# A change to a kernel

A Trainium2 kernel in raw Bass. Each change is traced through the code before it is run; then its result is given, and at the end why.

## The inputs

From the reference program:

~~~python
kernel_name = 'mk_conv_preact_d4_conv_nhwc256_r4_734199'
~~~

The reference program's inputs, by name, type and shape:

~~~text
x: float32 [8, 32, 32, 64]
L0_conv_wg: float32 [3, 3, 64]
L0_conv_wg1: float32 [3, 3, 64]
L0_conv_g_gamma: float32 [64]
L0_conv_g_beta: float32 [64]
L0_conv_g_mean: float32 [64]
L0_conv_g_var: float32 [64]
L0_conv_g1_gamma: float32 [64]
L0_conv_g1_beta: float32 [64]
L0_conv_g1_mean: float32 [64]
L0_conv_g1_var: float32 [64]
L0_conv_out_gamma: float32 [64]
L0_conv_out_beta: float32 [64]
L0_conv_out_mean: float32 [64]
L0_conv_out_var: float32 [64]
L1_conv_kernel: float32 [3, 3, 64, 64]
L1_conv_bias: float32 [64]
L2_conv_ln_g: float32 [64]
L2_conv_ln_b: float32 [64]
L2_conv_in_proj_w: float32 [256, 64]
L2_conv_conv_w: float32 [128, 4]
L2_conv_conv_b: float32 [128]
L2_conv_x_proj_w: float32 [36, 128]
L2_conv_dt_proj_w: float32 [128, 4]
L2_conv_dt_proj_b: float32 [128]
L2_conv_A_log: float32 [128, 16]
L2_conv_D: float32 [128]
L2_conv_out_proj_w: float32 [64, 128]
L2_conv_proj_w: float32 [64, 64]
L2_conv_proj_b: float32 [64]
L2_conv_skip_scale: float32 [1]
~~~

## The kernel

This version passes the check below. Parts that the changes do not touch are left out, as marked.

~~~python
import concourse.bass as bass
from concourse import mybir
from contextlib import ExitStack
fp32 = mybir.dt.float32
bf16 = mybir.dt.bfloat16
ALU = mybir.AluOpType
ACT = mybir.ActivationFunctionType
AX = mybir.AxisListType
B, H, W, C = 8, 32, 32, 64
PAIRS = B // 2
HALVES = PAIRS // 2
L = H * W
P = 128
BLK = L // P
HB = 16
BANK = 512
D_STATE = 16
STEPS = 5
OFF_PE = 3
# ... lines 20 to 33 left out
def fused_blocks(nc, x, vec, mats, conv_w, in_w, xbc_w, xdt_w, dtp_w, out_w, proj_w, out):
    ctx = ExitStack()
    with ctx:
# ... lines 37 to 39 left out
        def S(name):
            if name not in sems:
                sems[name] = ctx.enter_context(nc.semaphore("s_" + name))
            return sems[name]
        xres = [sb(f"xres{k}", L) for k in range(2)]
        vecs = sb("vecs", NVEC + 32)
        mat = sb("mat", len(MAT) * P)
        convw = sb("convw", 9 * P)
        inw = sb("inw", 4 * C)
        xbcw = sb("xbcw", 96)
        dtw = sb("dtw", P)
# ... lines 51 to 54 left out
        skipI = sb("skipI", P)
        diagD = sb("diagD", P)
# ... lines 57 to 59 left out
        diag = sb("diag", 18 * P)
        sel = ctx.enter_context(nc.sbuf_tensor("sel", [96, 32 * P], bf16))
        def mt(name):
            return mat[:, M[name] * P:(M[name] + 1) * P]
# ... lines 64 to 66 left out
        PS = [ctx.enter_context(nc.psum_tensor(f"ps{i}", [P, 2 * BANK], fp32)) for i in range(4)]
        ROWS34 = (H + 2) * W
        stage0 = [("fz", FRAME), ("fr", FRAME), ("hw", H * (W + 2)), ("X", ROWS34), ("Y", ROWS34)]
        stage0 += [(n, L) for n in ["XY", "sden", "R", "Dc", "Kx", "Ky", "g", "g1", "G", "G1", "Pmx", "Pmy", "P0", "Pe", "Sc"]]
        later = [("cfz", FRAME), ("X2", L), ("XNC", L), ("SZ", 2 * L), ("DL", 2 * L), ("DU", 2 * L), ("XS", 2 * L), ("BCS", L)]
        later += [(n, L) for n in ["W0", "W1", "W2", "W3", "W4", "W5", "R1"]] + [("HI", L // 2)]
        arena_cols = max(sum(n for _, n in stage0), sum(n for _, n in later))
        A, D = [], []
        for k in range(2):
            arena = sb(f"arena{k}", arena_cols)
            for parts, table in [(A, stage0), (D, later)]:
# ... lines 78 to 82 left out
            for t, names in [(A[k], [("st", 12), ("ag", 8), ("gn", 4), ("m", 16), ("v", 16), ("r", 16)])]:
# ... lines 84 to 89 left out
            for name, w in [("N2", 0), ("XC", 1), ("SQ", 2), ("XN", 3), ("XI", 0), ("V1", 1), ("N3", 0), ("T1", 1),
                            ("A2", 2), ("T2", 3), ("X3", 4), ("OT", 5)]:
                d[name] = d[f"W{w}"]
        UU = [D[0]["W4"], D[0]["W5"], D[1]["W4"], D[1]["W5"]]
        DA, DB, HS = [[D[0][f"W{2 * m + q}"] for q in range(2)] for m in range(3)]
        CB, HC = [[D[1][f"W{2 * m + q}"] for q in range(2)] for m in range(2)]
        block = ctx.enter_context(nc.Block())
        def img(t):
            return t[:, 0:L].rearrange("p (h w) -> p h w", h=H)
        def frm(t):
            return t[:, 0:FRAME].rearrange("p (h w) -> p h w", h=H + 2)
        def wrapped(t):
            return t[:, :].rearrange("p (h w) -> p h w", h=H)
        def blk(t, k):
            return t[:, k * P:(k + 1) * P]
        def half(t, n):
            return t[:, n * BANK:(n + 1) * BANK]
        N2 = D_STATE // 2
        def two_images(j, name):
            return D[j % 2][name][:, (j // 2) * L:(j // 2) * L + L]
# ... lines 110 to 114 left out
        def sobel_sums(eng, tt, k, h):
            fr, sob = frm(A[k]["fr"]), S(f"a{k}_sob")
            eng.wait_ge(S(f"a{k}_fri"), 4 * h + 4)
            tt(A[k]["X"].rearrange("p (h w) -> p h w", w=W), fr[:, :, 0:32], fr[:, :, 2:34], ALU.add).then_inc(sob, 1)
            tt(A[k]["Y"].rearrange("p (h w) -> p h w", w=W), fr[:, :, 2:34], fr[:, :, 0:32], ALU.subtract).then_inc(sob, 1)
# ... lines 120 to 122 left out
        def _(sp):
# ... lines 124 to 127 left out
            for dst, src in [(convw, conv_w), (inw, in_w), (xbcw, xbc_w), (xdtw, xdt_w), (dtpw, dtp_w),
                             (outw, out_w), (projw, proj_w)]:
                sp.dma_start(dst[:, :], src).then_inc(S("weights"), 16)
            with sp.Fori(0, HALVES) as h:
# ... lines 132 to 140 left out
        def _(pool):
# ... lines 142 to 146 left out
            def root(t, wait, n, done):
                pool.wait_ge(S(wait), n)
                tt(t["gn"][:, 0:1], t["gn"][:, 0:1], cpow[:, 0:1], ALU.pow).then_inc(S(done), 1)
# ... lines 150 to 152 left out
            for k in range(2):
                pool.memset(A[k]["fz"], 0.0).then_inc(S("frame_zero"), 1)
            with pool.Fori(0, HALVES) as h:
# ... lines 156 to 159 left out
                for k in range(2):
                    root(A[k], "gvar", 8 * h + k + 1, "grstd")
                sobel_sums(pool, tt, 1, h)
                for k in range(2):
                    a = A[k]
                    pool.wait_ge(S("a_XYone"), 2 * h + k + 1)
                    tt(a["XY"][:, 0:L], a["X"][:, 0:L], a["Y"][:, 0:L], ALU.mult).then_inc(S("a_XY"), 1)
                for k in range(2):
                    a = A[k]
# ... lines 169 to 173 left out
                    f_in = frm(a["fz"])[:, 1:33, 1:33]
# ... lines 175 to 179 left out
                with pool.Fori(0, STEPS) as t:
                    for k in range(2):
                        a = A[k]
                        pool.wait_ge(S(f"a{k}_h"), (STEPS + 1) * h + t + 1)
                        pool.wait_ge(S(f"mix{k}"), ONE + STEPS * h + t)
                        pool.wait_ge(S("a_Pe"), 2 * h + k + 1)
                        pool.wait_ge(S("a_Sc"), 2 * h + k + 1)
                        hc = wrapped(a["hw"])[:, :, 1:33]
                        tt(img(a["X"]), img(a["Pe"]), hc, ALU.mult).then_inc(S(f"a{k}_e"), 1)
                        pool.wait_ge(S(f"a{k}_Wc"), (STEPS + 1) * h + t + 1)
                        tt(a["G1"][:, :], a["g"][:, :], a["Sc"][:, :], ALU.add).then_inc(S(f"a{k}_U"), 1)
# ... lines 191 to 203 stand in the diff
                    pool.wait_ge(S("rx"), 4 * h + j + 1)
                    du = two_images(j, "DU")
                    tt(du, du, two_images(j, "DL"), ALU.subtract).then_inc(S("spw"), 1)
                def delta_u(j):
                    pool.wait_ge(S("delta"), 4 * h + j + 1)
                    tt(two_images(j, "DU"), two_images(j, "DL"), two_images(j, "XS"), ALU.mult).then_inc(S("du"), 1)
# ... lines 210 to 215 left out
                for j in range(4):
                    with pool.Fori(N2 * j, N2 * j + N2) as n2:
# ... lines 218 to 227 left out
                for k in range(2):
                    root(D[k], "gvar", 8 * h + 6 + k + 1, "grstd")
        @block.tensor
        def _(pe):
            mm = nc.tensor.matmul
            pe.wait_ge(S("mats"), 16)
            pe.wait_ge(S("weights"), 16 * 7)
            mm(PS[3][:, 0:P], xdtw[:, :], dtpw[:, :], start=True, stop=True).then_inc(S("dtw_ps"), 1)
            pe.wait_ge(S("dtw"), 1)
            pe.wait_ge(S("diag"), len(PE_TAPS) + 1)
            def transposes(src, dst):
                for n in range(BLK):
                    last = nc.tensor.transpose(blk(dst, n), blk(src, n), ident)
                return last
# ... lines 242 to 253 stand in the diff
                    last = mm(half(ps, n)[0:w.shape[1], :], w, half(src, n), start=True, stop=True)
                return last
            with pe.Fori(0, HALVES) as h:
                for k in range(2):
                    pe.wait_ge(S(f"loaded{k}"), 32 * h + 32)
                    transposes(D[k]["R1"], PS[2 * k]).then_inc(S("a_xT"), 1)
                for k in range(2):
                    group_mean(A[k], k, 8 * h + k + 1)
# ... lines 262 to 268 stand in the diff
                    g, ps = img(a["g"]), img(PS[2 * k])
                    for n in range(2):
                        r = slice(HB * n, HB * n + HB)
                        mm(ps[:, r, :], mt("roll_diff"), img(a["g1"])[:, r, :], start=True, stop=False)
                        mm(ps[:, r, 0:31], ident, g[:, r, 1:32], start=False, stop=False)
                        mm(ps[:, r, 31:32], ident, g[:, r, 0:1], start=False, stop=False)
                        mm(ps[:, r, 1:32], mt("neg_ident"), g[:, r, 0:31], start=False, stop=False)
                        last = mm(ps[:, r, 0:1], mt("neg_ident"), g[:, r, 31:32], start=False, stop=True)
                    last.then_inc(S("a_div"), 1)
                def rolls(k):
                    a = A[k]
                    pe.wait_ge(S("a_Pmy"), 2 * h + k + 1)
                    project(PS[2 * k + 1], mt("roll_down"), a["Pmy"]).then_inc(S("a_rollm"), 1)
                    pe.wait_ge(S("a_Ppy"), 2 * h + k + 1)
                    pe.wait_ge(S("a_Pe"), 2 * h + k + 1)
                    project(PS[2 * k], mt("roll_up"), a["R"]).then_inc(S("a_rollp"), 1)
# ... lines 285 to 292 left out
                with pe.Fori(0, STEPS) as t:
                    for k in range(2):
                        a = A[k]
                        it = STEPS * h + t
                        for name, mname, src in [("c5", "roll_up", "Pmy"), ("c6", "roll_down", "sden"), ("e", "ident", "X"), ("ab", "ident", "R")]:
                            pe.wait_ge(S(f"a{k}_{name}"), it + 1)
                            if name == "c5":
                                pe.wait_ge(S("a_Q6"), 2 * h + k + 1)
                                pe.wait_ge(S(f"a{k}_h"), (STEPS + 1) * h + t + 1)
# ... lines 302 to 343 stand in the diff
                plain(pe)
                def rows_of(j, n2, q):
                    if j > 3:
                        return
                    base, bcs = N2 * (4 * h + j), two_images(j, "BCS")
                    pe.wait_ge(S(f"dbu{q}"), ONE + base + n2)
                    for n in range(2):
                        last = mm(half(PS[q], n), sel[:, bass.ds((2 * n2 + q) * P, P)], half(bcs, n)[0:96, :], start=True, stop=True)
                    last.then_inc(S(f"bb{q}"), 1)
                    pe.wait_ge(S(f"cb{1 - q}"), ONE + base + n2 + q)
                    for n in range(2):
                        last = mm(half(PS[2], n), sel[:, bass.ds((2 * n2 + q + D_STATE) * P, P)], half(bcs, n)[0:96, :], start=True, stop=True)
                    last.then_inc(S(f"cps{q}"), 1)
                def sum_of(j, n2, q, start=False):
                    pe.wait_ge(S(f"hc{q}"), ONE + N2 * (4 * h + j) + n2 + 1)
                    for n in range(2):
                        last = mm(half(PS[3], n), ident, half(HC[q], n), start=start, stop=True, skip_group_check=True)
                    last.then_inc(S(f"sum{q}"), 1)
                def skip(k):
                    for n in range(BLK):
                        mm(blk(PS[2 * k], n), blk(D[k]["XNC"], n), skipI[:, :], start=(n % 4 == 0), stop=False, skip_group_check=True)
                def out_proj(j):
                    k, b = j % 2, j // 2
                    pe.wait_ge(S("y_read"), ONE + 4 * h + j + 1)
                    for n in range(BLK):
                        last = mm(blk(PS[2 * k], n)[:, C * b:C * b + C], blk(D[k]["SZ"], BLK * b + n), outw[:, :],
                                  start=False, stop=True, skip_group_check=True)
                    if b == 1:
                        last.then_inc(S("mo"), 1)
# ... lines 373 to 375 left out
                for j in range(4):
# ... lines 377 to 379 left out
                    for n in range(2):
                        mm(half(PS[3], n), diagD[:, :], half(two_images(j, "XS"), n), start=False, stop=True, skip_group_check=True)
# ... lines 382 to 384 left out
                    with pe.Fori(1, N2 - 2) as n2:
# ... lines 386 to 410 left out
                for k in range(2):
                    pe.wait_ge(S("v1"), 2 * h + k + 1)
                    project(PS[2 * k], projw[:, :], D[k]["V1"]).then_inc(S("proj"), 1)
# ... lines 414 to 416 left out
                for k in range(2):
                    group_mean(D[k], k, 8 * h + 6 + k + 1)
                for k in range(2):
                    pe.wait_ge(S("t1"), 2 * h + k + 1)
                    pe.wait_ge(S("gvar"), 8 * h + 6 + k + 1)
                    for n in range(BLK):
                        last = mm(blk(PS[2 * k + 1], n), blk(D[k]["T1"], n), mt("dct"), start=True, stop=True, skip_group_check=True)
                    last.then_inc(S("dct1"), 1)
# ... lines 425 to 427 left out
                for k in range(2):
                    d = D[k]
                    pe.wait_ge(S("t2"), 2 * h + k + 1)
                    for n in range(BLK):
                        if n % 4 == 0:
                            mm(half(PS[2 * k + 1], n // 4), mt("dct"), half(d["T2"], n // 4), start=True, stop=False, skip_group_check=True)
                        last = mm(blk(PS[2 * k + 1], n), blk(d["X3"], n), ident, start=False, stop=True, skip_group_check=True)
                    last.then_inc(S("final"), 1)
        @block.scalar
        def _(act):
            def av(out_, in_, func, scale=1.0, bias=0.0):
                return nc.scalar.activation(out_, in_, func, bias=bias, scale=scale)
            def gnorm(t, out_, in_, n):
                act.wait_ge(S("gshift"), n)
                return av(out_, in_, ACT.Identity, t["gn"][:, 0:1], t["gn"][:, 1:2])
            act.wait_ge(S("dtw_ps"), 1)
            av(dtw[:, :], PS[3][:, 0:P], ACT.Identity).then_inc(S("dtw"), 1)
# ... lines 445 to 448 left out
            with act.Fori(0, HALVES) as h:
                for k in range(2):
                    act.wait_ge(S("a_xT"), 2 * h + k + 1)
                    av(xres[k][:, :], PS[2 * k][:, :], ACT.Identity).then_inc(S("a_x"), 1)
                for k in range(2):
                    a = A[k]
                    act.wait_ge(S("a_x"), 2 * h + k + 1)
                    gnorm(a, frm(a["fz"])[:, 1:33, 1:33], img(xres[k]), 8 * h + k + 1).then_inc(S("a_fz"), 1)
                def frames(k):
                    a = A[k]
                    fr = frm(a["fr"])
                    gnorm(a, fr[:, 1:33, 1:33], img(xres[k]), 8 * h + k + 1).then_inc(S(f"a{k}_fri"), 1)
                    act.wait_ge(S(f"a{k}_fri"), 4 * h + 1)
                    av(fr[:, 1:33, 0:1], fr[:, 1:33, 2:3], ACT.Identity).then_inc(S(f"a{k}_fri"), 1)
                    av(fr[:, 1:33, 33:34], fr[:, 1:33, 31:32], ACT.Identity).then_inc(S(f"a{k}_fri"), 1)
                    act.wait_ge(S(f"a{k}_fri"), 4 * h + 3)
                    av(fr[:, 0:1, :], fr[:, 2:3, :], ACT.Identity)
                    av(fr[:, 33:34, :], fr[:, 31:32, :], ACT.Identity).then_inc(S(f"a{k}_fri"), 1)
                    gnorm(a, wrapped(a["hw"])[:, :, 1:33], img(xres[k]), 8 * h + k + 1).then_inc(S(f"a{k}_h"), 1)
                def first_taps(k):
                    act.wait_ge(S("a_fz"), 2 * h + k + 1)
                    for name, w in [("g1", 0), ("g", 1)]:
                        col = V_WG + 9 * (1 - w)
                        av(img(A[k][name]), frm(A[k]["fz"])[:, 0:H, 0:W], ACT.Identity, vecs[:, col:col + 1]).then_inc(S("a_tap0"), 1)
                def squares(k):
                    a = A[k]
                    act.wait_ge(S("a_sobel"), 2 * h + k + 1)
                    av(a["Dc"][:, 0:L], a["R"][:, 0:L], ACT.Square, 0.5).then_inc(S(f"a{k}_sq"), 1)
                    av(a["Kx"][:, 0:L], a["XY"][:, 0:L], ACT.Square, 0.5).then_inc(S(f"a{k}_sq"), 1)
                    act.wait_ge(S(f"a{k}_sq"), 2 * h + 2)
                    av(a["X"][:, 0:L], a["Dc"][:, 0:L], ACT.Identity, 1.0, 1.0)
                    av(a["Y"][:, 0:L], a["Kx"][:, 0:L], ACT.Identity, 1.0, 1.0).then_inc(S("a_XYone"), 1)
                def reciprocal(k):
                    a = A[k]
# ... lines 483 to 486 left out
                def relu(k, w):
                    t = A[k]["g1" if w == 0 else "g"]
# ... lines 489 to 491 left out
                def from_D(k):
                    a = A[k]
                    act.wait_ge(S("a_D"), 2 * h + k + 1)
                    act.wait_ge(S("stored"), ONE + 256 * h)
                    plain(act)
                    av(a["P0"], a["Dc"], ACT.Identity, 2.0, -1.0)
                    av(a["Sc"], a["Dc"], ACT.Identity, 2 * DT).then_inc(S("a_P0"), 1)
                frames(0)
                first_taps(0)
                frames(1)
                first_taps(1)
                squares(0)
                squares(1)
                reciprocal(0)
                relu(0, 0)
                relu(0, 1)
                reciprocal(1)
                from_D(0)
                relu(1, 0)
                from_D(1)
                relu(1, 1)
                for k in range(2):
                    a = A[k]
                    act.wait_ge(S("a_rollm"), 2 * h + k + 1)
                    act.wait_ge(S("a_Pm"), 2 * h + k + 1)
                    av(a["Kx"][:, :], PS[2 * k + 1][:, :], ACT.Identity).then_inc(S("a_Q5"), 1)
                    act.wait_ge(S("a_rollp"), 2 * h + k + 1)
                    av(a["Ky"][:, :], PS[2 * k][:, :], ACT.Identity).then_inc(S("a_Q6"), 1)
                with act.Fori(0, STEPS) as t:
                    for k in range(2):
                        hw = wrapped(A[k]["hw"])
                        act.wait_ge(S(f"a{k}_h"), (STEPS + 1) * h + t + 1)
                        av(hw[:, :, 0:1], hw[:, :, 32:33], ACT.Identity)
                        av(hw[:, :, 33:34], hw[:, :, 1:2], ACT.Identity).then_inc(S(f"a{k}_wrap"), 1)
                for k in range(2):
                    a = A[k]
                    act.wait_ge(S(f"a{k}_h"), (STEPS + 1) * h + STEPS + 1)
# ... lines 529 to 543 stand in the diff
                def first_reads(k, b):
                    d, i, cols = D[k], 4 * h + 2 * b + k, slice(b * L, b * L + L)
                    act.wait_ge(S("bc"), i + 1)
                    if b == 1:
                        act.wait_ge(S("bcs"), ONE + i - 1)
                    av(d["HI"][0:96, :], PS[2 * k + 1][0:96, :], ACT.Identity).then_inc(S("hi"), 1)
# ... lines 550 to 553 left out
                    av(two_images(j, "DL"), two_images(j, "DL"), ACT.Exp, -1.0).then_inc(S("ex"), 1)
                def ln_of(j):
                    act.wait_ge(S("sp"), 4 * h + j + 1)
                    av(UU[j], UU[j], ACT.Ln).then_inc(S("ln"), 1)
                def middle(k, b):
# ... lines 559 to 571 stand in the diff
                    middle(1, b)
                    exp_of(2 * b)
                    exp_of(2 * b + 1)
                    if b == 0:
                        ln_of(0)
# ... lines 577 to 583 left out
                def copy_c(j, n2, q):
                    act.wait_ge(S(f"cps{q}"), N2 * (4 * h + j) + n2 + 1)
                    act.wait_ge(S(f"hc{q}"), ONE + N2 * (4 * h + j) + n2)
                    av(CB[q], PS[2][:, :], ACT.Identity).then_inc(S(f"cb{q}"), 1)
# ... lines 588 to 591 left out
                for j in range(4):
                    with act.Fori(0, N2 - 1) as n2:
                        for q in range(2):
                            copy_c(j, n2, q)
                            decay(j, n2 + 1, q)
# ... lines 597 to 605 stand in the diff
                for k in range(2):
                    act.wait_ge(S("n3T"), 2 * h + k + 1)
                    av(D[k]["T1"], PS[2 * k][:, :], ACT.Identity).then_inc(S("t1"), 1)
                for k in range(2):
                    act.wait_ge(S("dct1"), 2 * h + k + 1)
                    act.wait_ge(S("gshift"), 8 * h + 6 + k + 1)
                    a2, ps = D[k]["A2"].rearrange("p (k w) -> p w k", k=H), PS[2 * k + 1][:, :].rearrange("p (w k) -> p w k", w=W)
                    av(a2[:, :, 1:H], ps[:, :, 1:H], ACT.Identity, D[k]["gn"][:, 0:1])
                    av(a2[:, :, 0:1], ps[:, :, 0:1], ACT.Identity, D[k]["gn"][:, 0:1], D[k]["gn"][:, 1:2]).then_inc(S("a2"), 1)
                for k in range(2):
                    act.wait_ge(S("a2T"), 2 * h + k + 1)
                    av(D[k]["T2"], PS[2 * k][:, :], ACT.Identity).then_inc(S("t2"), 1)
                for k in range(2):
                    act.wait_ge(S("final"), 2 * h + k + 1)
                    av(D[k]["OT"], PS[2 * k + 1][:, :], ACT.Identity).then_inc(S("ot"), 1)
        @block.vector
        def _(dve):
# ... lines 623 to 631 left out
            for n, name in enumerate(["g", "g1", "out"]):
                ts(par[:, 6 + n:7 + n], vc(name + "_var"), BN_EPS, None, ALU.add).then_inc(S("bn_var"), 1)
            dve.wait_ge(S("mats"), 16)
            for t in PE_TAPS:
                ts(blk(diag, t), ident, vecs[:, V_WG + t:V_WG + t + 1], None, ALU.mult).then_inc(S("diag"), 1)
            ts(skipI[:, :], ident, vc("skip"), None, ALU.mult)
            ts(diagD[:, :], ident, vc("m_D"), None, ALU.mult)
            nc.vector.tensor_copy(sel[:, :].rearrange("k (j m) -> k j m", m=P),
                                  vecs[0:96, NVEC:NVEC + 32].unsqueeze(2).to_broadcast([96, 32, P])).then_inc(S("diag"), 1)
# ... lines 641 to 649 left out
            def stats(src, t, h, g, k):
                step, n0 = S(f"gstep{k}"), 20 * h + 5 * g
                nc.vector.bn_stats(t["st"][:, 0:6], half(src, 0)).then_inc(step, 1)
                nc.vector.bn_stats(t["st"][:, 6:12], half(src, 1)).then_inc(step, 1)
# ... lines 654 to 657 left out
                stt(t["ag"][:, 1:2], t["ag"][:, 0:1], t["ag"][:, 0:1], t["ag"][:, 1:2], ALU.mult, ALU.add).then_inc(S("stats"), 1)
            def group_var(t, h, g, k):
                step, n0, n = S(f"gstep{k}"), 20 * h + 5 * g + 3, 8 * h + 2 * g + k + 1
                dve.wait_ge(S("gmean"), n)
                ts(t["ag"][:, 2:4], PS[2 * k + 1][:, 0:2], 1.0, None, ALU.mult).then_inc(step, 1)
                dve.wait_ge(step, n0 + 1)
                stt(t["ag"][:, 4:5], t["ag"][:, 2:3], t["ag"][:, 2:3], t["ag"][:, 3:4], ALU.mult, ALU.subtract).then_inc(step, 1)
                dve.wait_ge(step, n0 + 2)
                ts(t["gn"][:, 0:1], t["ag"][:, 4:5], -1.0, GN_EPS, ALU.mult, ALU.add).then_inc(S("gvar"), 1)
            def group_shift(t, h, g, k):
                dve.wait_ge(S("grstd"), 8 * h + 2 * g + k + 1)
                stt(t["gn"][:, 1:2], t["ag"][:, 2:3], -(H ** 0.5) if g == 3 else -1.0, t["gn"][:, 0:1], ALU.mult, ALU.mult).then_inc(S("gshift"), 1)
            def group_norms(ts_, h, g):
                for k in range(2):
# ... lines 672 to 677 stand in the diff
                d, step, n0 = D[k], S(f"lstep{k}"), 6 * h + 3 * g
                dve.wait_ge(S(["n2T", "mo"][g]), 2 * h + k + 1)
                nc.vector.reduce_sum(d["m"][:, :], v3(PS[2 * k]), axis=AX.X).then_inc(step, 1)
                dve.wait_ge(step, n0 + 1)
                ts(d["m"][:, :], d["m"][:, :], 1.0 / C, None, ALU.mult).then_inc(step, 1)
                dve.wait_ge(step, n0 + 2)
                tt(v3(d["XC"]), v3(PS[2 * k]), d["m"][:, :].unsqueeze(2).to_broadcast([P, 16, C]), ALU.subtract).then_inc(S("xc"), 1)
            def variance(k, h, g):
                d, step, n0 = D[k], S(f"lstep{k}"), 6 * h + 3 * g
                dve.wait_ge(S("csq"), 4 * h + 2 * g + k + 1)
                nc.vector.reduce_sum(d["v"][:, :], v3(d["SQ"]), axis=AX.X).then_inc(step, 1)
                dve.wait_ge(step, n0 + 3)
                ts(d["v"][:, :], d["v"][:, :], 1.0 / C, LN_EPS, ALU.mult, ALU.add).then_inc(S("lvar"), 1)
            def normalize(k, h, g):
                d = D[k]
                dve.wait_ge(S("lrstd"), 4 * h + 2 * g + k + 1)
                tt(v3(d["XN"]), v3(d["XC"]), d["r"][:, :].unsqueeze(2).to_broadcast([P, 16, C]), ALU.mult).then_inc(S(["xn", "xn2"][g]), 1)
            with dve.Fori(0, HALVES) as h:
                for k in range(2):
                    dve.wait_ge(S("a_x"), 2 * h + k + 1)
                    stats(xres[k], A[k], h, 0, k)
                group_norms(A, h, 0)
                def sobel(k):
                    a = A[k]
                    fr = frm(a["fr"])
                    X = a["X"].rearrange("p (h w) -> p h w", w=W)
                    Y = a["Y"].rearrange("p (h w) -> p h w", w=W)
# ... lines 705 to 708 left out
                    stt(X, fr[:, :, 1:33], 2.0, X, ALU.mult, ALU.add).then_inc(sob, 1)
                    dve.wait_ge(sob, 4 * h + 3)
                    tt(img(a["XY"]), Y[:, 0:32, :], Y[:, 2:34, :], ALU.add).then_inc(sob, 1)
                    tt(img(a["R"]), X[:, 2:34, :], X[:, 0:32, :], ALU.subtract)
                    dve.wait_ge(sob, 4 * h + 4)
                    stt(img(a["XY"]), Y[:, 1:33, :], 2.0, img(a["XY"]), ALU.mult, ALU.add).then_inc(S("a_sobel"), 1)
                def taps(k, w):
                    t = img(A[k]["g1" if w == 0 else "g"])
                    i = 4 * h + 2 * k + w
                    dve.wait_ge(S("a_tap0"), i + 1)
                    for tap in range(1, OFF_PE):
                        if tap > 1:
                            dve.wait_ge(S("a_tap"), (OFF_PE - 1) * i + tap - 1)
                        col = V_WG + 9 * (1 - w) + tap
                        stt(t, frm(A[k]["fz"])[:, 0:H, tap:tap + W], vecs[:, col:col + 1], t, ALU.mult, ALU.add).then_inc(S("a_tap"), 1)
                def merge(k, w):
                    t = A[k]["g1" if w == 0 else "g"]
                    i = 4 * h + 2 * k + w
                    dve.wait_ge(S("a_tap"), (OFF_PE - 1) * (i + 1))
                    dve.wait_ge(S(f"a_conv{w}"), 2 * h + k + 1)
                    tt(t, t, PS[2 * k + 1 - w][:, :], ALU.add).then_inc(S("a_merge"), 1)
                def denominator(k):
                    a = A[k]
                    dve.wait_ge(S("a_XYone"), 2 * h + k + 1)
                    tt(a["sden"], a["X"][:, 0:L], a["Y"][:, 0:L], ALU.add).then_inc(S("a_sum"), 1)
                    dve.wait_ge(S("a_XY"), 2 * h + k + 1)
                    dve.wait_ge(S("a_sum"), 2 * h + k + 1)
                    stt(a["sden"], a["sden"], 2 * DT, a["XY"], ALU.mult, ALU.add).then_inc(S("a_den"), 1)
                def fractions(k):
                    a, newton = A[k], S("a_newton")
# ... lines 739 to 741 left out
                    stt(a["R"], a["sden"], -2.0, a["R"], ALU.add, ALU.mult).then_inc(newton, 1)
                    dve.wait_ge(newton, 4 * h + 2 * k + 2)
                    stt(a["Dc"], a["XY"], -1.0, a["R"], ALU.mult, ALU.mult).then_inc(S("a_D"), 1)
                    stt(a["Kx"], a["Y"][:, 0:L], -2 * DT, a["R"], ALU.mult, ALU.mult)
                    stt(a["Ky"], a["X"][:, 0:L], -2 * DT, a["R"], ALU.mult, ALU.mult).then_inc(S("a_K"), 1)
                def y_neighbours(k):
                    a = A[k]
                    dve.wait_ge(S("a_K"), 2 * h + k + 1)
                    dve.wait_ge(S(f"a{k}_G"), 2 * h + 1)
                    tt(a["Pmy"], a["Ky"], a["G1"], ALU.subtract).then_inc(S("a_Pmy"), 1)
                    tt(a["R"], a["Ky"], a["G1"], ALU.add).then_inc(S("a_Ppy"), 1)
                def x_neighbours(k):
                    a = A[k]
                    dve.wait_ge(S(f"a{k}_G"), 2 * h + 2)
                    tt(a["Pmx"], a["Kx"], a["G"], ALU.subtract)
                    tt(a["G"], a["Kx"], a["G"], ALU.add).then_inc(S("a_Pm"), 1)
                def minus_E(k):
                    a = A[k]
                    dve.wait_ge(S("a_div"), 2 * h + k + 1)
                    tt(a["Pe"], a["Dc"], PS[2 * k][:, :], ALU.mult).then_inc(S("a_Pe"), 1)
                sobel(0)
                sobel(1)
                taps(0, 0)
                denominator(0)
                taps(0, 1)
                merge(0, 0)
                denominator(1)
                merge(0, 1)
                fractions(0)
                taps(1, 0)
                taps(1, 1)
# ... lines 773 to 787 stand in the diff
                    dve.wait_ge(S("a_Q6"), 2 * h + k + 1)
                    dve.wait_ge(S(f"mix{k}"), ONE + it)
# ... lines 790 to 795 stand in the diff
                    dve.wait_ge(S(f"a{k}_abm"), it + 1)
                    tt(a["R"], a["R"], a["XY"], ALU.add).then_inc(S(f"a{k}_ab"), 1)
                def new_h(k, t):
                    a = A[k]
                    dve.wait_ge(S(f"mix{k}"), ONE + STEPS * h + t + 1)
# ... lines 801 to 831 stand in the diff
                    if b == 1:
                        dve.wait_ge(S("xs"), i - 1)
                    w = [vecs[:, V_CONVW + t:V_CONVW + t + 1] for t in range(4)]
                    ts(d["XI"], PS[2 * k][:, :], w[3], None, ALU.mult).then_inc(S("cstep"), 1)
                    for t in range(1, 4):
                        dve.wait_ge(S("cstep"), 3 * i + t)
                        stt(d["XI"][:, t:L], PS[2 * k][:, 0:L - t], w[3 - t], d["XI"][:, t:L], ALU.mult, ALU.add)\
                            .then_inc(S("cstep") if t < 3 else S("cconv"), 1)
                def rest(k, b):
                    d, i = D[k], 4 * h + 2 * b + k
                    dve.wait_ge(S("hi"), i + 1)
                    tt(d["R1"][0:96, :], PS[2 * k + 1][0:96, :], d["HI"][0:96, :], ALU.subtract).then_inc(S("r1"), 1)
                def parts(k, b):
                    d, i, cols = D[k], 4 * h + 2 * b + k, slice(b * L, b * L + L)
# ... lines 846 to 848 left out
                def relu_x(k, b):
                    dve.wait_ge(S("absx"), 4 * h + 2 * b + k + 1)
                    ts(D[k]["DU"][:, b * L:b * L + L], PS[2 * k][:, :], vc("m_dt_b"), 0.0, ALU.add, ALU.max).then_inc(S("rx"), 1)
                def one_plus(j):
                    e = two_images(j, "DL")
                    dve.wait_ge(S("ex"), 4 * h + j + 1)
                    ts(UU[j], e, 1.0, None, ALU.add).then_inc(S("uu"), 1)
                    dve.wait_ge(S("uu"), 4 * h + j + 1)
                    stt(e, UU[j], -1.0, e, ALU.add, ALU.subtract).then_inc(S("sp"), 1)
                def delta(j):
                    dve.wait_ge(S("ln"), 4 * h + j + 1)
# ... lines 860 to 865 stand in the diff
                rest(1, 0)
                relu_x(1, 0)
                parts(0, 0)
                parts(1, 0)
# ... lines 870 to 883 left out
                def scans(j, n2):
                    for q in range(2):
# ... lines 886 to 892 left out
                        nc.vector.tensor_tensor_scan(HS[q], DA[q], DB[q], 0.0, ALU.mult, ALU.add).then_inc(S(f"scan{q}"), 1)
                def gate(j):
                    dve.wait_ge(S("sum1"), ONE + N2 * (4 * h + j + 1))
                    tt(two_images(j, "SZ"), PS[3][:, :], two_images(j, "SZ"), ALU.mult).then_inc(S("y_read"), 1)
                for j in range(4):
# ... lines 898 to 904 left out
                    with dve.Fori(1, N2) as n2:
# ... lines 906 to 911 left out
                normalize(0, h, 1)
                normalize(1, h, 1)
                for k in range(2):
                    d = D[k]
                    dve.wait_ge(S("proj"), 2 * h + k + 1)
                    stt(d["X3"].rearrange("p (w h) -> p h w", w=W), img(PS[2 * k]), vc("proj_b"), img(d["X2"]), ALU.add, ALU.add).then_inc(S("X3"), 1)
                    dve.wait_ge(S("X3"), 2 * h + k + 1)
                    stats(d["X3"], d, h, 3, k)
                group_norms(D, h, 3)
def kernel(**inputs):
# ... lines 922 to 928 left out
    for n in VEC:
# ... lines 930 to 941 left out
        else:
            cols.append(np.broadcast_to(v["L2_conv_skip_scale"], (P,)))
    wg = v["L0_conv_wg"].reshape(9, C).T
    wg1 = v["L0_conv_wg1"].reshape(9, C).T
    row32 = np.zeros((P, 32), np.float32)
    row32[np.arange(P), np.arange(P) % 32] = 1.0
    vec = np.concatenate([np.stack(cols, axis=1), two(wg), two(wg1), v["L2_conv_conv_w"], v["L2_conv_A_log"], row32], axis=1)
    r = np.arange(P)
    eye = np.eye(P, dtype=np.float32)
# ... lines 951 to 953 left out
    up = np.zeros((P, P), np.float32)
    up[prev, r] = 1.0
    down = np.zeros((P, P), np.float32)
# ... lines 957 to 960 left out
    dct = np.zeros((P, P), np.float32)
# ... lines 962 to 965 left out
    conv_w = np.zeros((P, 9, P), np.float32)
    proj_w = np.zeros((P, P), np.float32)
# ... lines 968 to 974 left out
    arrays = {"x": v["x"], "vec": vec, "mats": mats, "conv_w": conv_w.reshape(P, 9 * P), "in_w": in_w,
# ... lines 976 to 980 left out
    out = nc.dram_tensor("out", (B, H, W, C), fp32, kind="ExternalOutput").ap()
# ... lines 982 to 984 left out
~~~

## The check

Each version is built for the chip and then run in the instruction-level simulator with its race detector on. The run must end, and the outputs must be finite and agree with the reference within bounds. A version can fail by a data race, a semaphore race, a deadlock, NaN or inf, wrong values, a read of memory that it has not written, or a refusal by the build. The simulator fills memory that was never written with NaN and refuses most reads of bytes that still belong to an earlier tile.

## Change 1, to the kernel above

~~~diff
--- before.py
+++ after.py
@@ -191,13 +191,9 @@
                         pool.wait_ge(S(f"a{k}_U"), STEPS * h + t + 1)
                         tt(img(a["g"]), img(a["P0"]), hc, ALU.mult).then_inc(S(f"a{k}_Wc"), 1)
                 for k in range(2):
-                    a = A[k]
-                    pool.wait_ge(S("a_bnout"), 2 * h + k + 1)
-                    tt(xres[k][:, :], xres[k][:, :], a["X"][:, 0:L], ALU.add).then_inc(S("x1"), 1)
-                for g in (1, 2):
-                    for k in range(2):
-                        root(D[k], "gvar", 8 * h + 2 * g + k + 1, "grstd")
-                for k in range(2):
+                    root(D[k], "gvar", 8 * h + 2 + k + 1, "grstd")
+                for k in range(2):
+                    root(D[k], "gvar", 8 * h + 4 + k + 1, "grstd")
                     layer_root(D[k], 4 * h + k + 1)
                 def relu_part(j):
                     pool.wait_ge(S("sp"), 4 * h + j + 1)
@@ -242,12 +238,11 @@
             def group_mean(t, k, n):
                 pe.wait_ge(S("stats"), n)
                 mm(PS[2 * k + 1][:, 0:2], mt("group_mean"), t["ag"][:, 0:2], start=True, stop=True).then_inc(S("gmean"), 1)
-            def conv3(ps, taps, frame, first=0):
-                for n in range(2):
-                    for tap in range(first, 9):
-                        dy, dx = tap // 3, tap % 3
-                        last = mm(half(ps, n), taps(tap), frame[:, dy + HB * n:dy + HB * n + HB, dx:dx + W],
-                                  start=(tap == first), stop=(tap == 8))
+            def conv_taps(ps, taps, frame, n, chosen, first=0):
+                for tap in chosen:
+                    dy, dx = tap // 3, tap % 3
+                    last = mm(half(ps, n), taps(tap), frame[:, dy + HB * n:dy + HB * n + HB, dx:dx + W],
+                              start=(tap == first), stop=(tap == 8))
                 return last
             def project(ps, w, src):
                 for n in range(2):
@@ -262,7 +257,10 @@
                 def depthwise(k, w):
                     pe.wait_ge(S("a_fz"), 2 * h + k + 1)
                     pe.wait_ge(S("gvar"), 8 * h + k + 1)
-                    conv3(PS[2 * k + 1 - w], lambda tap: blk(diag, 9 * (1 - w) + tap), frm(A[k]["fz"]), OFF_PE).then_inc(S(f"a_conv{w}"), 1)
+                    for n in range(2):
+                        last = conv_taps(PS[2 * k + 1 - w], lambda tap: blk(diag, 9 * (1 - w) + tap), frm(A[k]["fz"]),
+                                         n, range(OFF_PE, 9), OFF_PE)
+                    last.then_inc(S(f"a_conv{w}"), 1)
                 def divergence(k):
                     a = A[k]
                     pe.wait_ge(S(f"a{k}_gg1"), 2 * h + 2)
@@ -302,42 +300,58 @@
                             for n in range(2):
                                 last = mm(half(PS[2 * k], n), mt(mname), half(a[src], n), start=(name == "c5"), stop=(name == "ab"))
                         last.then_inc(S(f"mix{k}"), 1)
-                for k in range(2):
-                    pe.wait_ge(S("x1"), 2 * h + k + 1)
-                    group_mean(D[k], k, 8 * h + 2 + k + 1)
-                for k in range(2):
-                    pe.wait_ge(S("c_fz"), 2 * h + k + 1)
-                    conv3(PS[2 * k], lambda tap: blk(convw, tap), frm(D[k]["cfz"])).then_inc(S("c_conv"), 1)
-                for k in range(2):
-                    group_mean(D[k], k, 8 * h + 4 + k + 1)
-                for k in range(2):
+                def conv_part(k, n, chosen):
+                    return conv_taps(PS[2 * k], lambda tap: blk(convw, tap), frm(D[k]["cfz"]), n, chosen)
+                def n2_pixels(k):
                     pe.wait_ge(S("n2"), 2 * h + k + 1)
                     transposes(D[k]["N2"], PS[2 * k]).then_inc(S("n2T"), 1)
-                for k in range(2):
+                def xn_channels(k):
                     pe.wait_ge(S("xn"), 2 * h + k + 1)
                     transposes(D[k]["XN"], PS[2 * k + 1]).then_inc(S("xnT"), 1)
-                for b in range(2):
+                group_mean(D[0], 0, 8 * h + 2 + 1)
+                pe.wait_ge(S("c_fz"), 2 * h + 1)
+                conv_part(0, 0, range(9))
+                group_mean(D[1], 1, 8 * h + 2 + 2)
+                conv_part(0, 1, range(9)).then_inc(S("c_conv"), 1)
+                pe.wait_ge(S("c_fz"), 2 * h + 2)
+                conv_part(1, 0, range(5))
+                group_mean(D[0], 0, 8 * h + 4 + 1)
+                conv_part(1, 0, range(5, 9))
+                n2_pixels(0)
+                conv_part(1, 1, range(9)).then_inc(S("c_conv"), 1)
+                def in_proj(k, b):
                     rows = slice(C * b, C * b + C)
-                    for k in range(2):
-                        d, i = D[k], 4 * h + 2 * b + k
-                        pe.wait_ge(S("xnc"), 2 * h + k + 1)
-                        if b == 1:
-                            pe.wait_ge(S("rx"), i - 1)
-                        for n in range(2):
-                            last = mm(half(PS[2 * k], n), inw[rows, 0:P], half(d["XNC"], n)[rows, :], start=True, stop=True)
-                        last.then_inc(S("xi"), 1)
-                        if b == 1:
-                            pe.wait_ge(S("r1"), i - 1)
-                        for n in range(2):
-                            last = mm(half(PS[2 * k + 1], n), inw[rows, P:2 * P], half(d["XNC"], n)[rows, :], start=True, stop=True)
-                        last.then_inc(S("z"), 1)
-                    for k in range(2):
-                        d, i = D[k], 4 * h + 2 * b + k
-                        xs = d["XS"][:, b * L:b * L + L]
-                        pe.wait_ge(S("sz"), i + 1)
-                        pe.wait_ge(S("xs"), i + 1)
-                        project(PS[2 * k + 1], xbcw[:, :], xs).then_inc(S("bc"), 1)
-                        project(PS[2 * k], dtw[:, :], xs).then_inc(S("dt"), 1)
+                    d, i = D[k], 4 * h + 2 * b + k
+                    pe.wait_ge(S("xnc"), 2 * h + k + 1)
+                    if b == 1:
+                        pe.wait_ge(S("rx"), i - 1)
+                    for n in range(2):
+                        last = mm(half(PS[2 * k], n), inw[rows, 0:P], half(d["XNC"], n)[rows, :], start=True, stop=True)
+                    last.then_inc(S("xi"), 1)
+                    if b == 1:
+                        pe.wait_ge(S("r1"), i - 1)
+                    for n in range(2):
+                        last = mm(half(PS[2 * k + 1], n), inw[rows, P:2 * P], half(d["XNC"], n)[rows, :], start=True, stop=True)
+                    last.then_inc(S("z"), 1)
+                def x_proj(k, b):
+                    i = 4 * h + 2 * b + k
+                    xs = D[k]["XS"][:, b * L:b * L + L]
+                    pe.wait_ge(S("sz"), i + 1)
+                    pe.wait_ge(S("xs"), i + 1)
+                    project(PS[2 * k + 1], xbcw[:, :], xs).then_inc(S("bc"), 1)
+                    project(PS[2 * k], dtw[:, :], xs).then_inc(S("dt"), 1)
+                xn_channels(0)
+                group_mean(D[1], 1, 8 * h + 4 + 2)
+                n2_pixels(1)
+                in_proj(0, 0)
+                xn_channels(1)
+                in_proj(1, 0)
+                x_proj(0, 0)
+                x_proj(1, 0)
+                in_proj(0, 1)
+                in_proj(1, 1)
+                x_proj(0, 1)
+                x_proj(1, 1)
                 pe.wait_ge(S("r1"), 4 * h + 4)
                 pe.wait_ge(S("rx"), 4 * h + 4)
                 pe.wait_ge(S("bcs"), ONE + 4 * h + 4)
@@ -529,15 +543,15 @@
                     av(img(a["X"]), wrapped(a["hw"])[:, :, 1:33], ACT.Relu, par[:, 4:5], par[:, 5:6]).then_inc(S("a_bnout"), 1)
                 for k in range(2):
                     gnorm(D[k], frm(D[k]["cfz"])[:, 1:33, 1:33], img(xres[k]), 8 * h + 2 + k + 1).then_inc(S("c_fz"), 1)
-                for k in range(2):
+                def norm2(k):
                     gnorm(D[k], D[k]["N2"], D[k]["X2"], 8 * h + 4 + k + 1).then_inc(S("n2"), 1)
-                for k in range(2):
-                    act.wait_ge(S("xc"), 4 * h + k + 1)
+                def square(k, g):
+                    act.wait_ge(S("xc"), 4 * h + 2 * g + k + 1)
                     av(D[k]["SQ"], D[k]["XC"], ACT.Square).then_inc(S("csq"), 1)
-                for k in range(2):
+                def layer_scale(k):
                     act.wait_ge(S("xnT"), 2 * h + k + 1)
                     av(D[k]["XNC"], PS[2 * k + 1][:, :], ACT.Identity, vc("ln_g"), vc("ln_b")).then_inc(S("xnc"), 1)
-                def silus(k, b):
+                def silu_x(k, b):
                     i = 4 * h + 2 * b + k
                     act.wait_ge(S("cconv"), i + 1)
                     av(D[k]["XS"][:, b * L:b * L + L], D[k]["XI"], ACT.Silu, 1.0, vc("m_conv_b")).then_inc(S("xs"), 1)
@@ -559,13 +573,25 @@
                     d, i, cols = D[k], 4 * h + 2 * b + k, slice(b * L, b * L + L)
                     act.wait_ge(S("r1"), i + 1)
                     av(d["BCS"][0:96, cols], d["R1"][0:96, :], ACT.Identity).then_inc(S("mid"), 1)
+                def silu_z(k, b):
+                    act.wait_ge(S("z"), 4 * h + 2 * b + k + 1)
+                    av(D[k]["SZ"][:, b * L:b * L + L], PS[2 * k + 1][:, :], ACT.Silu).then_inc(S("sz"), 1)
+                norm2(0)
+                square(0, 0)
+                layer_scale(0)
+                norm2(1)
+                square(1, 0)
+                silu_z(0, 0)
+                layer_scale(1)
+                silu_x(0, 0)
+                silu_z(1, 0)
+                silu_x(1, 0)
                 for b in range(2):
-                    for k in range(2):
-                        i = 4 * h + 2 * b + k
-                        act.wait_ge(S("z"), i + 1)
-                        av(D[k]["SZ"][:, b * L:b * L + L], PS[2 * k + 1][:, :], ACT.Silu).then_inc(S("sz"), 1)
-                    silus(0, b)
-                    silus(1, b)
+                    if b == 1:
+                        silu_z(0, 1)
+                        silu_z(1, 1)
+                        silu_x(0, 1)
+                        silu_x(1, 1)
                     first_reads(0, b)
                     first_reads(1, b)
                     middle(0, b)
@@ -597,9 +623,8 @@
                     for q in range(2):
                         copy_c(j, N2 - 1, q)
                         decay(j + 1, 0, q)
-                for k in range(2):
-                    act.wait_ge(S("xc"), 4 * h + 2 + k + 1)
-                    av(D[k]["SQ"], D[k]["XC"], ACT.Square).then_inc(S("csq"), 1)
+                square(0, 1)
+                square(1, 1)
                 for k in range(2):
                     act.wait_ge(S("xn2T"), 2 * h + k + 1)
                     av(D[k]["V1"], PS[2 * k + 1][:, :], ACT.Identity, vc("ln_g"), vc("ln_b")).then_inc(S("v1"), 1)
@@ -672,6 +697,9 @@
                     group_var(ts_[k], h, g, k)
                 for k in range(2):
                     group_shift(ts_[k], h, g, k)
+            def group_norm(t, h, g, k):
+                group_var(t, h, g, k)
+                group_shift(t, h, g, k)
             def v3(t):
                 return t[:, :].rearrange("p (g c) -> p g c", c=C)
             def center(k, h, g):
@@ -773,15 +801,7 @@
                 fractions(1)
                 dve.wait_ge(S("stored"), ONE + 256 * h)
                 plain(dve)
-                y_neighbours(0)
-                merge(1, 0)
-                x_neighbours(0)
-                minus_E(0)
-                merge(1, 1)
-                y_neighbours(1)
-                x_neighbours(1)
-                minus_E(1)
-                def products(k, t):
+                def products(k, t, between=None):
                     a, it = A[k], STEPS * h + t
                     hw = wrapped(a["hw"])
                     hc = hw[:, :, 1:33]
@@ -790,6 +810,8 @@
                     dve.wait_ge(S(f"a{k}_h"), (STEPS + 1) * h + t + 1)
                     tt(img(a["Pmy"]), img(a["Kx"]), hc, ALU.mult).then_inc(S(f"a{k}_c5"), 1)
                     tt(img(a["sden"]), img(a["Ky"]), hc, ALU.mult).then_inc(S(f"a{k}_c6"), 1)
+                    if between:
+                        between()
                     dve.wait_ge(S(f"a{k}_wrap"), it + 1)
                     tt(img(a["R"]), img(a["Pmx"]), hw[:, :, 0:32], ALU.mult)
                     tt(img(a["XY"]), img(a["G"]), hw[:, :, 2:34], ALU.mult).then_inc(S(f"a{k}_abm"), 1)
@@ -801,31 +823,45 @@
                     dve.wait_ge(S(f"a{k}_U"), STEPS * h + t + 1)
                     dve.wait_ge(S(f"a{k}_Wc"), (STEPS + 1) * h + t + 2)
                     tt(wrapped(a["hw"])[:, :, 1:33], img(PS[2 * k]), img(a["G1"]), ALU.add).then_inc(S(f"a{k}_h"), 1)
+                y_neighbours(0)
+                merge(1, 0)
+                x_neighbours(0)
+                merge(1, 1)
+                minus_E(0)
+                y_neighbours(1)
                 products(0, 0)
+                x_neighbours(1)
+                minus_E(1)
                 with dve.Fori(0, STEPS - 1) as t:
                     products(1, t)
                     new_h(0, t)
                     products(0, t + 1)
                     new_h(1, t)
-                products(1, STEPS - 1)
-                new_h(0, STEPS - 1)
-                new_h(1, STEPS - 1)
-                for k in range(2):
+                products(1, STEPS - 1, lambda: new_h(0, STEPS - 1))
+                def add_stage0(k):
+                    dve.wait_ge(S("a_bnout"), 2 * h + k + 1)
+                    tt(xres[k][:, :], xres[k][:, :], A[k]["X"][:, 0:L], ALU.add).then_inc(S("x1"), 1)
                     dve.wait_ge(S("x1"), 2 * h + k + 1)
                     stats(xres[k], D[k], h, 1, k)
-                group_norms(D, h, 1)
-                for k in range(2):
+                def add_conv(k):
                     dve.wait_ge(S("c_conv"), 2 * h + k + 1)
                     stt(D[k]["X2"], PS[2 * k][:, :], vc("conv_bias"), xres[k][:, :], ALU.add, ALU.add).then_inc(S("X2"), 1)
                     dve.wait_ge(S("X2"), 2 * h + k + 1)
                     stats(D[k]["X2"], D[k], h, 2, k)
-                group_norms(D, h, 2)
+                add_stage0(0)
+                group_norm(D[0], h, 1, 0)
+                new_h(1, STEPS - 1)
+                add_stage0(1)
+                group_norm(D[1], h, 1, 1)
+                add_conv(0)
+                group_norm(D[0], h, 2, 0)
                 center(0, h, 0)
                 variance(0, h, 0)
+                add_conv(1)
+                normalize(0, h, 0)
+                group_norm(D[1], h, 2, 1)
                 center(1, h, 0)
                 variance(1, h, 0)
-                normalize(0, h, 0)
-                normalize(1, h, 0)
                 def causal(k, b):
                     d, i = D[k], 4 * h + 2 * b + k
                     dve.wait_ge(S("xi"), i + 1)
@@ -860,6 +896,7 @@
                     dve.wait_ge(S("spw"), 4 * h + j + 1)
                     tt(two_images(j, "DL"), UU[j], two_images(j, "DU"), ALU.add).then_inc(S("delta"), 1)
                 causal(0, 0)
+                normalize(1, h, 0)
                 causal(1, 0)
                 rest(0, 0)
                 relu_x(0, 0)
~~~

### Trace

1. Hunks in order.
 - Pool: the `x1` add leaves Pool; the roots become D[0], D[1] for g=1, then root and `layer_root` per k.
 - PE: `conv3` becomes `conv_taps` (one half, a chosen tap range); `depthwise` loops over it.
 - PE, after the steps: `group_mean`, conv parts, transposes, `in_proj` and `x_proj` are interleaved per k, in PS[0..3].
 - ACT: `norm2`, `square`, `layer_scale`, `silu_z`, `silu_x` are reordered; the tail squares use `square(k, 1)`.
 - DVE: `group_norm` per image; `products` gains `between`; the start-up order changes, with `products(0, 0)` placed before `x_neighbours(1)` and `minus_E(1)`; `add_stage0` does the `x1` add; `add_conv` and the layer norm are staggered; `normalize(1, h, 0)` moves after `causal(0, 0)`.

2. Shared counters with h=0. DVE raises `stats` in the order g1k0, g1k1, g2k0, g2k1, giving 3, 4, 5, 6. PE waits 3, 4, 5, 6 in that order, and `gmean` follows. `gvar` comes from `group_norm` in the same order, and Pool roots take 3, 4, 5, then `layer_root` 1, then 6, then `layer_root` 2. Does Pool block on `lvar` 1 before root 6? `variance(0, h, 0)` on DVE precedes `group_norm(D[1], h, 2, 1)`, so the orders agree.

3. The moved add. It was on Pool behind `a_bnout`; `add_stage0` keeps `dve.wait_ge(S("a_bnout"), 2 * h + k + 1)` and waits on its own `x1` before `stats`. Both operands are SBUF fp32, which DVE may read.

4. `conv_taps`, on k=1, half 0: `range(5)` starts at tap 0 with `start=True`, then `group_mean(D[0], 0, ...)` writes PS[1], then `range(5, 9)` ends with `stop`. The group in PS[2] stays open while another bank is written. The Trainium skill says `first_mm` clears only the bank that it writes, so the partial sum in PS[2] survives.

5. `products(1, STEPS - 1, lambda: new_h(0, STEPS - 1))`. `new_h(0, 4)` waits `mix0` at ONE+5. PE issues that after c5, c6, e and ab of image 0 for it=4, all available because `products(0, 4)` ran in loop trip t=3. It also needs `a0_U` 5 and `a0_Wc` 6 from Pool trip t=4, k=0, which depends on the earlier `mix0`. No dependency on the second half of `products(1, 4)` appears.

6. Start-up order on DVE with h=0. The new sequence is `y_neighbours(0)`, `merge(1, 0)`, `x_neighbours(0)`, `merge(1, 1)`, `minus_E(0)`, `y_neighbours(1)`, `products(0, 0)`, `x_neighbours(1)`, `minus_E(1)`. At the point where `products(0, 0)` starts, DVE has raised `a_Pmy` to 2, `a_Ppy` to 2, `a_Pm` to 1 and `a_Pe` to 1. What does `products(0, 0)` need?

7. Its first wait is `a_Q6` at 2h+1 = 1. ACT trip k=0 needs `a_rollm` 1, `a_Pm` 1 and `a_rollp` 1. PE's `rolls(0)` needs `a_Pmy` 1, `a_Ppy` 1 and `a_Pe` 1. All of these are raised. The PE calls at lines 285 to 292 are left out, so their order cannot be read; granting that `rolls(0)` is reachable, `a_Q6` reaches 1. The `a0_h` value of 1 comes from `frames(0)`. So the c5 and c6 products can be issued. `between` is None here.

8. The next wait is `dve.wait_ge(S(f"a{k}_wrap"), it + 1)`, so `a0_wrap` at 1. The printed producer is ACT's `av(hw[:, :, 33:34], hw[:, :, 1:2], ACT.Identity).then_inc(S(f"a{k}_wrap"), 1)`, inside `with act.Fori(0, STEPS) as t`. No other printed line raises it. The wait has no ONE in it, unlike the pre-credited `mix` waits, so it counts exactly those increments.

9. When does ACT enter that loop? Directly ahead of it stands `for k in range(2):` with `act.wait_ge(S("a_rollm"), 2 * h + k + 1)`, `act.wait_ge(S("a_Pm"), 2 * h + k + 1)`, and `act.wait_ge(S("a_rollp"), 2 * h + k + 1)`. Both trips run before the first wrap. Trip k=1 with h=0 needs `a_Pm` at 2. That value comes from `tt(a["G"], a["Kx"], a["G"], ALU.add).then_inc(S("a_Pm"), 1)` in `x_neighbours(1)`.

10. `x_neighbours(1)` is behind `products(0, 0)` in DVE's own stream, and DVE's stream is stopped at `a0_wrap`. ACT is stopped at `a_Pm` with value 1 against 2. The cycle is DVE waiting for `a0_wrap` ≥ 1, ACT's wrap behind `a_Pm` ≥ 2, and `a_Pm` behind DVE. The `a_rollp` wait of the same trip closes a second cycle: `rolls(1)` waits `a_Pe` at 2, which only `minus_E(1)` raises, also behind `products(0, 0)`.

11. Could instruction order be rearranged around the stall? These are semaphore waits in each engine's instruction stream; the Trainium skill describes ScalarE and VectorE queues as strict FIFO, so nothing later passes. In the old order `x_neighbours(1)` and `minus_E(1)` preceded `products(0, 0)`, so `a_Pm` and `a_Pe` were both 2. The ACT block is not in the diff: its hunk starts at the `a_bnout` relu, after the wrap loop. The cycle is therefore created by the move.

12. Remaining places. ACT's `layer_scale(0)` before `norm2(1)` needs `xnT` 1: `normalize(0, h, 0)` precedes `group_norm(D[1], h, 2, 1)`, and PE's `xn_channels(0)` precedes `group_mean(D[1], 1, ...)`. No cycle there. `normalize(1, h, 0)` after `causal(0, 0)` needs `xi` 1; PE's `in_proj(0, 0)` precedes `xn_channels(1)`, so that one is consistent as well. Neither is reached in any case.

13. Weighing. The start-up cycle occurs in the first `HALVES` trip on every schedule and does not depend on timing. No race was found in the earlier changed code, and nothing printed makes the build refuse an operand. The forecast is a hang in the first half: DVE at `a0_wrap`, ACT at `a_Pm`, with PE and Pool then stuck behind them.

Verdict before the run: it deadlocks (chance of passing: 3 in 100).

### Result

The version deadlocked.

~~~text
DeadlockException: Deadlock detected!
simulate(): machine quiescent with 21 timeline(s) still parked — deadlock:
  core 0 I-1660: parked on SemWait { wait: SyncWait { sync_type: semaphore, id: 220, ant_name: Some("s_a_Pm"), wait_mode: sem_ge_reg, wait_value: None, wait_reg: Some("Activation_tmp_1559") }, receive_overhead_ns: 8 }
  core 0 I-2296: parked on SemWait { wait: SyncWait { sync_type: semaphore, id: 222, ant_name: Some("s_a0_wrap"), wait_mode: sem_ge_reg, wait_value: None, wait_reg: Some("DVE_tmp_2285") }, receive_overhead_ns: 7 }
  core 0 I-301: parked on SemWait { wait: SyncWait { sync_type: semaphore, id: 143, ant_name: Some("s_a_Pe"), wait_mode: sem_ge_reg, wait_value: None, wait_reg: Some("Pool_tmp_244") }, receive_overhead_ns: 8 }
[cut]
~~~

## Trying a fix

Steps 9 and 10 found this: Activation is parked on `s_a_Pm` and DVE on `s_a0_wrap`, while Pool waits on `s_a_Pe`. A repair must issue `x_neighbours(1)` and `minus_E(1)` before that wrap wait; the `between` slot does so and keeps c5 and c6 of `products(0, 0)` early.

~~~diff
--- before.py
+++ after.py
@@ -830,7 +830,5 @@
                 minus_E(0)
                 y_neighbours(1)
-                products(0, 0)
-                x_neighbours(1)
-                minus_E(1)
+                products(0, 0, lambda: (x_neighbours(1), minus_E(1)))
                 with dve.Fori(0, STEPS - 1) as t:
                     products(1, t)
~~~

`a_Pm` and `a_Pe` now reach 2 before DVE waits for `a0_wrap`, so ACT can finish its second roll copy and enter the wrap loop. The calls in the slot work on image 1 and share no tile with c5 and c6 of image 0. DVE had already passed `a_Q6`, so the early half is reachable. What remains is a fault hidden behind the hang, in the staggered norms or in left-out lines; the printed counters agree, so this weighs little. Chance of passing: 85 in 100.

The patched version passed the check.

The run confirms the cure: the first-half wait cycle is gone and no second fault was hidden; the patched version was not run on a chip. The text before the patch says "A repair must issue" both calls before the wrap wait; that is only one way. ACT's first wraps need only `a{k}_h`, so they could also be issued ahead of the roll copies. The patch gives up having image 0's `R` and `XY` products ahead of image 1's calls.

## Why change 1 failed

The rule comes from the code: a wait met only by an increment that stands behind that same wait, directly or through the waits of other engines, never ends. ACT's order, with both roll trips ahead of its wrap loop, was the same in the passing kernel. It was safe there because `x_neighbours(1)` and `minus_E(1)` stood before `products(0, 0)`.

A chip would be harmed too: these are semaphore waits in in-order streams, so it would hang (not run).

The trace in hindsight. The forecast of a hang was right, and steps 8 to 10 decided it.

Step 5 is false where it says c5, c6, e and ab are "all available because `products(0, 4)` ran": `a0_e` is raised by Pool's `tt(img(a["X"]), img(a["Pe"]), hc, ALU.mult)`, not by `products`. Its conclusion does not depend on this.

Step 7 granted that `rolls(0)` is reachable, the calls being left out. The first result settles that, since DVE got past `a_Q6`. The Pool part of step 13 is borne out; its PE part is not in the printed lines of the message.

To carry over. When work is moved ahead of other work on one engine, list each wait in the moved work, then every wait that the producer engine must pass before its increment, and follow those waits back in the same way through the other engines. Check that none of them needs an increment that now stands behind the wait from which the list began.
